# A change to a kernel

A Trainium2 kernel in raw Bass for eight cores. Each change is traced through the code before it is run; then its result is given, and at the end why.

## The inputs

From the reference program:

~~~python
kernel_name = 'mk_sandwich_d1_jaxref_r8_7ac624'
~~~

The reference program's inputs, by name, type and shape, before any split over the cores:

~~~text
L0_attn_hidden_states: float32 [4, 256, 512]
L0_attn_Wq: float32 [4096, 512]
L0_attn_Wk_down: float32 [256, 512]
L0_attn_Wv_down: float32 [256, 512]
L0_attn_Wk_up: float32 [1024, 256]
L0_attn_Wv_up: float32 [1024, 256]
L0_attn_Wo: float32 [512, 4096]
L0_ffn_gate_w: float32 [16, 512]
L0_ffn_w_gate_up: float32 [16, 256, 512]
L0_ffn_w_down: float32 [16, 512, 128]
L0_ffn_shared_w_gate_up: float32 [1024, 512]
L0_ffn_shared_w_down: float32 [512, 512]
~~~

## The kernel

This version passes the check below.

~~~python
from contextlib import ExitStack
import concourse.bass as bass
from concourse import mybir
ALU = mybir.AluOpType
ACT = mybir.ActivationFunctionType
AX_X = mybir.AxisListType.X
F32 = mybir.dt.float32
F32R = mybir.dt.float32r
P = 128
EPS = 1e-5
MASKED = -1e30
N_CORES = 8
B, S, HID = 4, 256, 512
OWN, BLOCK = 128, 64
CH = HID // P
NG, HPG, D = 8, 4, 128
LAT = 64
UPC = 2
KT = S // P
EARLY, LATE = slice(0, P), slice(P, P + S)
NE, INTER, SHARED = 16, 128, 512
N_SHARED_PAIRS = SHARED // INTER // 2
PAIRS = N_SHARED_PAIRS + NE // 2
QUARTER = 512
RAW_SLOTS, CUT_SLOTS = 6, 5
PROJECTED = [((), ())] * 2 + [((i,), (i,)) for i in range(NG - 4)] + [((NG - 4,), (NG - 4, NG - 3)), ((NG - 2,), (NG - 2,))]
def weight_stream():
    stream = [("q", 0), ("lat", 0), ("q", 1), ("k", 0), ("v", 0)]
    for i in range(NG):
        stream += [("o", j) for j in PROJECTED[i][0] + PROJECTED[i][1]]
        if i + 2 < NG:
            stream.append(("q", i + 2))
    stream += [("o", NG - 1), ("gu", 0)]
    for u in range(PAIRS):
        if u + 1 < PAIRS:
            stream.append(("gu", u + 1))
        if u >= 1:
            stream.append(("dn", u - 1))
    stream.append(("dn", PAIRS - 1))
    return list(dict.fromkeys(stream))
STREAM = weight_stream()
AT = {what: c for c, what in enumerate(STREAM)}
def quarters(c):
    return 2 if STREAM[c][0] == "dn" else 4
BY_QUARTERS = 2
def piece_quarters(c):
    return 1 if c < BY_QUARTERS else 2
WHOLE = ("k", "v")
CUT = [c for c, (what, _) in enumerate(STREAM) if what not in WHOLE]
RING_AT = {c: n for n, c in enumerate(CUT)}
PIECES = [(c, q) for c in CUT for q in range(0, quarters(c), piece_quarters(c))]
PIECE_AT = {(c, q + j): n for n, (c, q) in enumerate(PIECES) for j in range(piece_quarters(c))}
def pieces_to(what):
    return sum(c <= AT[what] for c, _ in PIECES)
TO_CUT = [("q", i + 3) for i in range(NG - 3)] + [("o", NG - 3), ("o", NG - 1), ("gu", 0)]
FFN_TO_CUT = [("gu", 3)] + [("dn", u) for u in range(1, PAIRS - 2)] + [("dn", PAIRS - 1)] * 2
WARM_START, WARM_FIRST, WARM_MIDDLE = 9, 15, 23
def build_program(nc, x, mask_in, w_q, w_lat, w_k, w_v, w_o, w_gate, w_gu, w_dn, out):
    dram = {"q": w_q, "o": w_o, "gu": w_gu, "dn": w_dn, "lat": w_lat, "k": w_k, "v": w_v}
    with ExitStack() as top:
        def sem(name):
            return top.enter_context(nc.semaphore(name))
        stages = []
        def allocators(stack):
            stages.append(stack)
            def tensor(name, shape, dt=F32):
                return stack.enter_context(nc.sbuf_tensor(name, shape, dt))
            return tensor, lambda name, shape: (tensor(f"{name}_hi", shape, F32R), tensor(f"{name}_lo", shape, F32R))
        def free():
            stages.pop().close()
        def fp(t):
            return t.bitcast(F32)
        psS = top.enter_context(nc.psum_tensor("psS", [P, 2, 512], F32))
        psT = top.enter_context(nc.psum_tensor("psT", [P, 2, 512], F32))
        psO = top.enter_context(nc.psum_tensor("psO", [P, 512], F32))
        psQ = top.enter_context(nc.psum_tensor("psQ", [P, 512], F32))
        psX = top.enter_context(nc.psum_tensor("psX", [P, 512], F32))
        psW = top.enter_context(nc.psum_tensor("psW", [P, 512], F32))
        bank_x = [psT[:, 0, :], psT[:, 1, :]]
        bank_lat = [psS[:, 0, :], psS[:, 1, :], psO[:], psW[:]]
        bank_k = [psT[:, 0, :], psT[:, 1, :]]
        bank_v = [psO[:], psW[:], psW[:], psW[:]]
        bank_gu = [psS[:, 0, :], psS[:, 1, :]]
        bank_hid = [psT[:, 0, 0:2 * OWN], psT[:, 1, 0:2 * OWN]]
        bank_y = psO[:]
        bank_x1 = [psX[:, 0:2 * P], psQ[:, 0:2 * P]]
        bank_logits = psW[:, 0:NE]
        sb, cut_pair = allocators(top)
        raw = [sb(f"raw{i}", [P, 4 * QUARTER]) for i in range(RAW_SLOTS)]
        cut_hi, cut_lo = zip(*[cut_pair(f"cut{i}", [P, 4 * QUARTER]) for i in range(CUT_SLOTS)])
        ident = sb("ident", [P, P])
        neg_half = sb("neg_half", [P, 1])
        waiter = sb("waiter", [P, 2])
        mask = sb("mask", [P, P + S])
        x_own, xn_own = sb("x_own", [P, HID]), sb("xn_own", [P, HID])
        xT_hi, xT_lo = cut_pair("xT", [P, CH, S])
        bn = sb("bn", [P, 5, 6])
        mean_var = sb("mean_var", [P, 5, 2])
        veps = sb("veps", [P, 5])
        rstd = sb("rstd", [P, 5])
        shift = sb("shift", [P, 2])
        q_sb = sb("q_sb", [P, HPG * D])
        q_turned = sb("q_turned", [P, 2, HPG, BLOCK])
        smax, nmax = sb("smax", [P, 4]), sb("nmax", [P, 4])
        rsum, rinv = sb("rsum", [P, 4]), sb("rinv", [P, 4])
        w_g = sb("w_g", [P, CH, NE])
        rank = sb("rank", [P, NE])
        gate_p, left, first, second = (sb(n, [P, NE]) for n in ("gate_p", "left", "first", "second"))
        comb = sb("comb", [P, NE])
        top1, top2, low_rank = (sb(n, [P, 1]) for n in ("top1", "top2", "low_rank"))
        tmax, tsum, tinv = (sb(n, [P, 1]) for n in ("tmax", "tsum", "tinv"))
        sb, cut_pair = allocators(ExitStack())
        lat = sb("lat", [P, 2, 2 * UPC, S])[:, :, 0:UPC, :]
        x_other, xn_other = sb("x_other", [P, HID]), sb("xn_other", [P, HID])
        free()
        sb, cut_pair = allocators(ExitStack())
        o_cut = {slot: cut_pair(f"o{slot}", [P, HPG, OWN]) for slot in (1, 2, 0)}
        o_hi, o_lo = zip(*[o_cut[slot] for slot in range(3)])
        pT = sb("pT", [P, 3 * 2 * P])
        probs = sb("probs", [P, 2, P + S])
        k_t = sb("k_t", [P, NG, S])
        v_t = sb("v_t", [P, KT, NG * D])
        free()
        sb, cut_pair = allocators(ExitStack())
        x1 = sb("x1", [P, HID])
        x1T = sb("x1T", [P, CH, OWN])
        y_mid = sb("y_mid", [P, HID])
        silu = sb("silu", [P, 2, 2 * INTER])
        hid = sb("hid", [P, 2, 2 * INTER])
        hid_hi, hid_lo = cut_pair("hid", [P, 2, 2 * OWN])
        free()
        x_in, xn = (x_own, x_other), (xn_own, xn_other)
        x_landed = [sem(f"x_landed{i}") for i in range(2)]
        mask_landed = sem("mask_landed")
        gate_landed = sem("gate_landed")
        first_landed = [[sem(f"first_landed{c}_{q}") for q in range(4)] for c in range(BY_QUARTERS)]
        raw_landed = [sem(f"raw_landed{i}") for i in range(RAW_SLOTS)]
        out_stored = sem("out_stored")
        const_step, consts_ready = sem("const_step"), sem("consts_ready")
        hi_done, cut_done = sem("hi_done"), sem("cut_done")
        stat_step, veps_done, rstd_done = sem("stat_step"), sem("veps_done"), sem("rstd_done")
        normed = sem("normed")
        turn_mm, xT_hi_done, xT_lo_done = sem("turn_mm"), sem("xT_hi_done"), sem("xT_lo_done")
        lat_mm, lat_even_done, lat_odd_done = sem("lat_mm"), sem("lat_even_done"), sem("lat_odd_done")
        k_mm, k_done = sem("k_mm"), sem("k_done")
        v_mm, v_done = sem("v_mm"), sem("v_done")
        q_mm, q_sb_done, qT_mm = sem("q_mm"), sem("q_sb_done"), sem("qT_mm")
        q_done = sem("q_done")
        score_mm, score_max, nmax_done = sem("score_mm"), sem("score_max"), sem("nmax_done")
        exp_done, rinv_done, prob_done = sem("exp_done"), sem("rinv_done"), sem("prob_done")
        pT_mm, pT_done = sem("pT_mm"), sem("pT_done")
        o_mm, o_hi_done, o_lo_done = sem("o_mm"), sem("o_hi_done"), sem("o_lo_done")
        w_mm = sem("w_mm")
        x1_added, x1_shifted = sem("x1_added"), sem("x1_shifted")
        x1T_done, router_mm, router_exp, router_step = sem("x1T_done"), sem("router_mm"), sem("router_exp"), sem("router_step")
        gu_mm, silu_done, hid_done = sem("gu_mm"), sem("silu_done"), sem("hid_done")
        hT_mm, hid_hi_done, hid_lo_done = sem("hT_mm"), sem("hid_hi_done"), sem("hid_lo_done")
        d_mm = sem("d_mm")
        y_centred, y_added = sem("y_centred"), sem("y_added")
        def landed(c, q):
            if c < len(first_landed):
                return first_landed[c][q], 16
            slot = c % RAW_SLOTS
            return raw_landed[slot], 16 * (c // RAW_SLOTS + (slot >= len(first_landed)))
        def used_up(c):
            what, i = STREAM[c]
            return {"q": (q_mm, i + 1), "lat": (lat_mm, 4), "k": (k_mm, NG), "v": (v_mm, 4), "o": (w_mm, i + 1),
                    "gu": (gu_mm, i + 1), "dn": (d_mm, i + 1)}[what]
        def is_cut(c, q):
            return cut_done, PIECE_AT[c, q] + 1
        def raw_piece(c, q):
            return raw[c % RAW_SLOTS][:, q * QUARTER:(q + piece_quarters(c)) * QUARTER]
        def cut_piece(slots, c, q):
            return slots[RING_AT[c] % CUT_SLOTS][:, q * QUARTER:(q + piece_quarters(c)) * QUARTER]
        def lat_view(bank, e):
            return bank[LAT * e:LAT * e + LAT, 0:S].rearrange("p (t a c r) -> p r a c t", a=2, c=UPC, r=2)
        X0, X1, A, R, Y = range(5)
        STAT_STEPS = 2
        block = top.enter_context(nc.Block())
        @block.sync
        def _(sp):
            def chunk(c):
                before = c - RAW_SLOTS
                if before >= 0 and STREAM[before][0] in WHOLE:
                    sp.wait_ge(*used_up(before))
                elif before >= 0:
                    sp.wait_ge(cut_done, sum(k <= before for k, _ in PIECES))
                what, i = STREAM[c]
                cols = quarters(c) * QUARTER
                slot = c % RAW_SLOTS
                sp.dma_start(raw[slot][:, 0:cols], dram[what][i]).then_inc(raw_landed[slot], 16)
            sp.dma_start(x_in[0][:], x[0:P]).then_inc(x_landed[0], 16)
            for c in range(len(first_landed)):
                for q in range(4):
                    at = slice(q * QUARTER, (q + 1) * QUARTER)
                    sp.dma_start(raw[c][:, at], dram[STREAM[c][0]][0][:, at]).then_inc(first_landed[c][q], 16)
                    if c == 0 and q == 0:
                        sp.dma_start(x_in[1][:], x[P:2 * P]).then_inc(x_landed[1], 16)
            for c in range(len(first_landed), len(STREAM)):
                chunk(c)
                if c == AT["k", 0]:
                    sp.dma_start(mask[:], mask_in).then_inc(mask_landed, 16)
                if c == RAW_SLOTS:
                    sp.dma_start(w_g[:], w_gate.rearrange("p (c e) -> p c e", c=CH)).then_inc(gate_landed, 16)
            sp.wait_ge(y_added, 1)
            sp.dma_start(out[:, 0:HID // 2], xn[0][:, 0:HID // 2]).then_inc(out_stored, 16)
            sp.wait_ge(out_stored, 32)
        @block.gpsimd
        def _(pool):
            nc.gpsimd.memset(ident[:], 0.0).then_inc(const_step, 1)
            nc.gpsimd.memset(neg_half[:], -0.5).then_inc(const_step, 1)
            pool.wait_ge(const_step, 2)
            nc.gpsimd.affine_select(out=ident[:], in_=ident[:], compare_op=ALU.not_equal, fill=1.0, base=0,
                                    pattern=[[-1, P]], channel_multiplier=1).then_inc(consts_ready, 1)
            def deviation(row):
                pool.wait_ge(veps_done, row + 1)
                nc.gpsimd.tensor_tensor(rstd[:, row:row + 1], veps[:, row:row + 1], neg_half[:],
                                        ALU.pow).then_inc(rstd_done, 1)
            for row in (X0, X1, A, R, Y):
                deviation(row)
        @block.tensor
        def _(pe):
            def three(dst, hi_l, lo_l, hi_r, lo_r, start, stop):
                nc.tensor.matmul(dst, hi_l, hi_r, start=start, stop=False)
                nc.tensor.matmul(dst, hi_l, lo_r, start=False, stop=False)
                return nc.tensor.matmul(dst, lo_l, hi_r, start=False, stop=stop)
            def three_each(dst, pairs, low_ready, start, stop):
                for n, (hi_l, _, (hi_r, lo_r)) in enumerate(pairs):
                    nc.tensor.matmul(dst, hi_l, hi_r, start=start and n == 0, stop=False)
                    nc.tensor.matmul(dst, hi_l, lo_r, start=False, stop=False)
                pe.wait_ge(*low_ready)
                for n, (_, lo_l, (hi_r, _)) in enumerate(pairs):
                    mm = nc.tensor.matmul(dst, lo_l, hi_r, start=False, stop=stop and n == len(pairs) - 1)
                return mm
            def weights(c, cols):
                pe.wait_ge(*is_cut(c, cols.start // QUARTER))
                slot = RING_AT[c] % CUT_SLOTS
                return cut_hi[slot][:, cols], cut_lo[slot][:, cols]
            def whole(c, cols):
                pe.wait_ge(*landed(c, 0))
                return raw[c % RAW_SLOTS][:, cols]
            def keep_warm(n):
                for _ in range(n):
                    nc.tensor.matmul(psX[:, 0:P], ident[:], ident[:], start=True, stop=True)
            def turn_x(t):
                for c in range(CH):
                    if t == 0 and c % 2 == 0:
                        pe.wait_ge(normed, 1 + c // 2)
                    if t == 1 and c == 0:
                        pe.wait_ge(normed, 3)
                    mm = nc.tensor.transpose(bank_x[t][:, c * P:(c + 1) * P], xn[t][:, c * P:(c + 1) * P], ident[:])
                mm.then_inc(turn_mm, 1)
            def queries(g, chs=range(CH)):
                if g:
                    pe.wait_ge(q_sb_done, g)
                if g in (2, 3):
                    pe.wait_ge(k_done, 2 * g + 2)
                pe.wait_ge(xT_hi_done, 1)
                for c in chs:
                    term = (xT_hi[:, c, 0:OWN], xT_lo[:, c, 0:OWN],
                            weights(AT["q", g], slice(c * QUARTER, (c + 1) * QUARTER)))
                    mm = three_each(psQ[:], [term], (xT_lo_done, 1), c == 0, c == CH - 1)
                    if c == CH - 1:
                        mm.then_inc(q_mm, 1)
            def turn_queries(g):
                pe.wait_ge(q_sb_done, g + 1)
                if g:
                    pe.wait_ge(q_done, g)
                for h in range(HPG):
                    mm = nc.tensor.transpose(psX[:, h * P:(h + 1) * P], q_sb[:, h * D:(h + 1) * D], ident[:])
                mm.then_inc(qT_mm, 1)
            def latents():
                pe.wait_ge(xT_lo_done, 2)
                for c, j in [(c, j) for js in ((0, 1), (2, 3)) for c in range(CH) for j in js]:
                    hi, lo = weights(AT["lat", 0], slice(c * QUARTER + j * P, c * QUARTER + (j + 1) * P))
                    mm = three(bank_lat[j][:, 0:S], hi, lo, xT_hi[:, c, :], xT_lo[:, c, :], c == 0, c == CH - 1)
                    if c == CH - 1:
                        mm.then_inc(lat_mm, 1)
            def latents_ready():
                pe.wait_ge(lat_even_done, 8)
                pe.wait_ge(lat_odd_done, 8)
            def keys(g, bank):
                for c in range(UPC):
                    at = c * NG * D + g * D
                    mm = nc.tensor.matmul(bank, whole(AT["k", 0], slice(at, at + D)), lat[:, 0, c, :],
                                          start=c == 0, stop=c == UPC - 1)
                mm.then_inc(k_mm, 1)
            def early_keys(g):
                latents_ready()
                if g >= 2:
                    pe.wait_ge(k_done, g - 1)
                keys(g, bank_k[g % 2][:, 0:S])
            def late_keys(g):
                pe.wait_ge(q_sb_done, g // 2)
                for j in range(2):
                    keys(g + j, psQ[:, j * S:(j + 1) * S])
            def values(n):
                t, half = n % 2, n // 2
                if n >= 2:
                    pe.wait_ge(v_done, n)
                for c in range(UPC):
                    at = c * NG * D + half * QUARTER
                    mm = nc.tensor.matmul(bank_v[n], lat[:, 1, c, t * P:(t + 1) * P],
                                          whole(AT["v", 0], slice(at, at + QUARTER)), start=c == 0, stop=c == UPC - 1)
                mm.then_inc(v_mm, 1)
            def scores(g):
                pe.wait_ge(q_done, g + 1)
                pe.wait_ge(k_done, g + 1)
                if g:
                    pe.wait_ge(score_max, 4 * g)
                for pair in range(2):
                    heads = slice(2 * pair, 2 * pair + 2)
                    nc.tensor.matmul(psS[:, pair, EARLY], q_turned[:, 0, heads, :], k_t[:, g, 0:P], start=True, stop=True)
                    nc.tensor.matmul(psS[:, pair, LATE], q_turned[:, 1, heads, :], k_t[:, g, :], start=True,
                                     stop=True).then_inc(score_mm, 1)
            def turn_probs(g):
                pe.wait_ge(prob_done, 4 * g + 4)
                if g:
                    pe.wait_ge(pT_done, g)
                else:
                    pe.wait_ge(k_done, 4)
                for pair in range(2):
                    to = pair * P
                    nc.tensor.transpose(psT[:, 0, to:to + P], probs[:, pair, 0:P], ident[:])
                    nc.tensor.transpose(psT[:, 0, 2 * P + to:3 * P + to], probs[:, pair, P:2 * P], ident[:])
                    mm = nc.tensor.transpose(psT[:, 1, to:to + P], probs[:, pair, 2 * P:3 * P], ident[:])
                mm.then_inc(pT_mm, 1)
            def attend(g):
                pe.wait_ge(pT_done, g + 1)
                if g:
                    pe.wait_ge(o_lo_done, g)
                if g % 4 == 0:
                    pe.wait_ge(v_done, 2 * (g // 4) + 2)
                at = slice(g * D, (g + 1) * D)
                nc.tensor.matmul(psO[:], v_t[:, 0, at], pT[:, 0:4 * P], start=True, stop=False)
                nc.tensor.matmul(psO[:, 2 * P:4 * P], v_t[:, 1, at], pT[:, 4 * P:6 * P], start=False,
                                 stop=True).then_inc(o_mm, 1)
            def project(g, heads):
                pe.wait_ge(o_hi_done, g + 1)
                if g == 0:
                    pe.wait_ge(v_done, 4)
                mm = three_each(psW[:], [(o_hi[g % 3][:, h, :], o_lo[g % 3][:, h, :],
                                          weights(AT["o", g], slice(h * QUARTER, (h + 1) * QUARTER))) for h in heads],
                                (o_lo_done, g + 1), g == 0 and 0 in heads, g == NG - 1 and HPG - 1 in heads)
                if HPG - 1 in heads:
                    mm.then_inc(w_mm, 1)
            pe.wait_ge(consts_ready, 1)
            keep_warm(WARM_START)
            turn_x(0)
            keep_warm(WARM_FIRST)
            queries(0, (0, 1))
            turn_x(1)
            queries(0, (2, 3))
            latents()
            turn_queries(0)
            queries(1)
            early_keys(0)
            scores(0)
            early_keys(1)
            early_keys(2)
            values(0)
            early_keys(3)
            values(1)
            turn_queries(1)
            for i in range(NG):
                before, behind = PROJECTED[i]
                turn_probs(i)
                if i < 2:
                    late_keys(2 * i + 4)
                for g in before:
                    project(g, (0, 1))
                if i + 1 < NG:
                    scores(i + 1)
                attend(i)
                if i + 2 < NG:
                    queries(i + 2)
                if i < 2:
                    values(i + 2)
                for g in behind:
                    project(g, (2, 3) if g in before else range(HPG))
                if i + 2 < NG:
                    turn_queries(i + 2)
            project(NG - 1, range(HPG))
            keep_warm(WARM_MIDDLE)
            def turn_x1():
                for c in range(CH):
                    if c % 2 == 0:
                        pe.wait_ge(normed, 4 + c // 2)
                    mm = nc.tensor.transpose(bank_x1[c // 2][:, c % 2 * P:(c % 2 + 1) * P], xn[0][:, c * P:(c + 1) * P],
                                             ident[:])
                    if c % 2:
                        mm.then_inc(turn_mm, 1)
            def gate_up(u, chs):
                pe.wait_ge(xT_hi_done, 3 + chs[-1] // 2)
                if u >= 2:
                    pe.wait_ge(hid_done, u - 1)
                for cs in (chs,) if u == 0 else [(c,) for c in chs]:
                    terms = [(xT_hi[:, c, 0:OWN], xT_lo[:, c, 0:OWN],
                              weights(AT["gu", u], slice(c * QUARTER, (c + 1) * QUARTER))) for c in cs]
                    mm = three_each(bank_gu[u % 2], terms, (xT_lo_done, 3 + cs[-1] // 2), 0 in cs, CH - 1 in cs)
                if CH - 1 in chs:
                    mm.then_inc(gu_mm, 1)
            def logits():
                pe.wait_ge(x1T_done, 2)
                pe.wait_ge(gate_landed, 16)
                for c in range(CH):
                    mm = nc.tensor.matmul(bank_logits, x1T[:, c, :], w_g[:, c, :], start=c == 0, stop=c == CH - 1)
                mm.then_inc(router_mm, 1)
            def turn_hidden(u):
                pe.wait_ge(hid_done, u + 1)
                if u >= 2:
                    pe.wait_ge(hid_lo_done, u - 1)
                for j in range(2):
                    mm = nc.tensor.transpose(bank_hid[u % 2][:, j * OWN:(j + 1) * OWN],
                                             hid[:, u % 2, j * INTER:(j + 1) * INTER], ident[:])
                mm.then_inc(hT_mm, 1)
            def down(u):
                pe.wait_ge(hid_hi_done, u + 1)
                ats = [slice(j * OWN, (j + 1) * OWN) for j in range(2)]
                for js in ((0, 1),) if u == PAIRS - 1 else ((0,), (1,)):
                    terms = [(hid_hi[:, u % 2, ats[j]], hid_lo[:, u % 2, ats[j]],
                              weights(AT["dn", u], slice(j * QUARTER, (j + 1) * QUARTER))) for j in js]
                    mm = three_each(bank_y, terms, (hid_lo_done, u + 1), u == 0 and 0 in js, u == PAIRS - 1 and 1 in js)
                mm.then_inc(d_mm, 1)
            turn_x1()
            gate_up(0, (0, 1))
            logits()
            gate_up(0, (2, 3))
            for u in range(PAIRS):
                if u + 1 < PAIRS:
                    gate_up(u + 1, range(CH))
                turn_hidden(u)
                if u >= 1:
                    down(u - 1)
            down(PAIRS - 1)
        @block.vector
        def _(dve):
            n_cut, n_stat = [0], [0]
            def cut(n):
                for c, q in PIECES[n_cut[0]:n_cut[0] + n]:
                    n_cut[0] += 1
                    dve.wait_ge(hi_done, n_cut[0])
                    nc.vector.tensor_tensor(cut_piece(cut_lo, c, q), raw_piece(c, q), fp(cut_piece(cut_hi, c, q)),
                                            ALU.subtract).then_inc(cut_done, 1)
            def stats(row, src):
                nc.vector.bn_stats(bn[:, row, :], src).then_inc(stat_step, 1)
                n_stat[0] += STAT_STEPS
                dve.wait_ge(stat_step, n_stat[0] - 1)
                nc.vector.bn_aggr(mean_var[:, row, :], bn[:, row, :]).then_inc(stat_step, 1)
                dve.wait_ge(stat_step, n_stat[0])
                nc.vector.tensor_scalar(veps[:, row:row + 1], mean_var[:, row, 1:2], EPS, None,
                                        ALU.add).then_inc(veps_done, 1)
            def normalise(dst, src, row, parts):
                dve.wait_ge(rstd_done, row + 1)
                for part in range(parts):
                    at = slice(part * HID // parts, (part + 1) * HID // parts)
                    nc.vector.tensor_scalar(dst[:, at], src[:, at], mean_var[:, row, 0:1], rstd[:, row:row + 1],
                                            ALU.subtract, ALU.mult).then_inc(normed, 1)
            def low(done_hi, count, dst, src, hi, done, by=1):
                dve.wait_ge(done_hi, count)
                nc.vector.tensor_tensor(dst, src, fp(hi), ALU.subtract).then_inc(done, by)
            def xT_low(t):
                at = slice(t * P, (t + 1) * P)
                low(xT_hi_done, t + 1, xT_lo[:, :, at], bank_x[t].rearrange("p (c q) -> p c q", c=CH),
                    xT_hi[:, :, at], xT_lo_done)
            def odd_latents(j):
                dve.wait_ge(lat_mm, j + 1)
                src, head = lat_view(bank_lat[j], 1), 2 * j + 1
                for r in range(2):
                    nc.vector.tensor_copy(lat[LAT * r:LAT * r + LAT, :, :, head * 32:head * 32 + 32],
                                          src[:, r]).then_inc(lat_odd_done, 1)
            def o_low(g):
                low(o_hi_done, g + 1, o_lo[g % 3][:].rearrange("p h (e q) -> p h e q", e=2),
                    psO[:].rearrange("p (e h q) -> p h e q", e=2, h=HPG),
                    o_hi[g % 3][:].rearrange("p h (e q) -> p h e q", e=2), o_lo_done)
            def row_max(g):
                for pair in range(2):
                    dve.wait_ge(score_mm, 2 * g + pair + 1)
                    nc.vector.memset(waiter[:, pair:pair + 1], 0.0)
                    for k, cols in enumerate((EARLY, LATE)):
                        i = 2 * pair + k
                        nc.vector.tensor_tensor_reduce(
                            out=probs[:, pair, cols], in0=psS[:, pair, cols], in1=mask[:, cols], scale=float(D) ** -0.5,
                            scalar=-3e38, op0=ALU.add, op1=ALU.max, accum_out=smax[:, i:i + 1]).then_inc(score_max, 1)
                dve.wait_ge(score_max, 4 * g + 4)
                nc.vector.tensor_scalar(nmax[:], smax[:], -1.0, None, ALU.mult).then_inc(nmax_done, 1)
            def normalise_probs(g):
                dve.wait_ge(exp_done, 4 * g + 4)
                nc.vector.reciprocal(rinv[:], rsum[:]).then_inc(rinv_done, 1)
                dve.wait_ge(rinv_done, g + 1)
                for i in range(4):
                    p = probs[:, i // 2, (EARLY, LATE)[i % 2]]
                    nc.vector.tensor_scalar(p, p, rinv[:, i:i + 1], None, ALU.mult).then_inc(prob_done, 1)
            for e in range(NE):
                nc.vector.memset(rank[:, e:e + 1], float(NE - e)).then_inc(router_step, 1)
            dve.wait_ge(x_landed[0], 16)
            stats(X0, x_in[0][:])
            normalise(xn[0], x_in[0], X0, 2)
            xT_low(0)
            cut(1)
            dve.wait_ge(x_landed[1], 16)
            stats(X1, x_in[1][:])
            cut(1)
            normalise(xn[1], x_in[1], X1, 1)
            cut(2)
            xT_low(1)
            cut(pieces_to(("lat", 0)) - n_cut[0])
            odd_latents(0)
            odd_latents(1)
            cut(pieces_to(("q", 1)) - n_cut[0])
            odd_latents(2)
            odd_latents(3)
            dve.wait_ge(mask_landed, 16)
            row_max(0)
            normalise_probs(0)
            cut(1)
            cut(1)
            for i in range(NG):
                todo = pieces_to(TO_CUT[i]) - n_cut[0]
                if i + 1 < NG:
                    row_max(i + 1)
                cut(min(2, todo))
                if i + 1 < NG:
                    normalise_probs(i + 1)
                o_low(i)
                cut(todo - min(2, todo))
            cut(2)
            n_router = [NE]
            def then(ins):
                n_router[0] += 1
                ins.then_inc(router_step, 1)
                dve.wait_ge(router_step, n_router[0])
            dve.wait_ge(w_mm, NG)
            stats(A, psW[:])
            dve.wait_ge(rstd_done, A + 1)
            nc.vector.scalar_tensor_tensor(out=x1[:], in0=psW[:], scalar=rstd[:, A:A + 1], in1=x_in[0][:],
                                           op0=ALU.mult, op1=ALU.add).then_inc(x1_added, 1)
            dve.wait_ge(x1_added, 1)
            stats(R, x1[:])
            nc.vector.scalar_tensor_tensor(out=shift[:, 0:1], in0=mean_var[:, A, 0:1], scalar=-1.0,
                                           in1=rstd[:, A:A + 1], op0=ALU.mult, op1=ALU.mult).then_inc(x1_added, 1)
            normalise(xn[0], x1, R, 2)
            cut(1)
            for half in range(2):
                cs = slice(2 * half, 2 * half + 2)
                low(xT_hi_done, 3 + half, xT_lo[:, cs, 0:OWN],
                    bank_x1[half].rearrange("p (c q) -> p c q", c=2), xT_hi[:, cs, 0:OWN], xT_lo_done)
            cut(2)
            def route():
                dve.wait_ge(router_mm, 1)
                then(nc.vector.tensor_reduce(tmax[:], bank_logits, AX_X, ALU.max))
                then(nc.vector.tensor_scalar(gate_p[:], bank_logits, tmax[:], None, ALU.subtract))
                dve.wait_ge(router_exp, 1)
                then(nc.vector.tensor_reduce(tsum[:], gate_p[:], AX_X, ALU.add))
                then(nc.vector.reciprocal(tinv[:], tsum[:]))
                then(nc.vector.tensor_scalar(gate_p[:], gate_p[:], tinv[:], None, ALU.mult))
            def choose(best, chosen, among):
                then(nc.vector.tensor_reduce(best[:], among[:], AX_X, ALU.max))
                then(nc.vector.scalar_tensor_tensor(out=chosen[:], in0=among[:], scalar=best[:], in1=rank[:],
                                                    op0=ALU.is_equal, op1=ALU.mult))
                then(nc.vector.tensor_reduce(low_rank[:], chosen[:], AX_X, ALU.max))
                then(nc.vector.tensor_scalar(chosen[:], rank[:], low_rank[:], None, ALU.is_equal))
            def combine():
                then(nc.vector.tensor_tensor(tsum[:], top1[:], top2[:], ALU.add))
                then(nc.vector.reciprocal(tinv[:], tsum[:]))
                then(nc.vector.tensor_tensor(first[:], first[:], second[:], ALU.add))
                then(nc.vector.scalar_tensor_tensor(out=comb[:], in0=first[:], scalar=tinv[:], in1=gate_p[:],
                                                    op0=ALU.mult, op1=ALU.mult))
            def hidden(u):
                dve.wait_ge(silu_done, u + 1)
                if u >= 2:
                    dve.wait_ge(hT_mm, u - 1)
                gate_up = bank_gu[u % 2]
                if u < N_SHARED_PAIRS:
                    nc.vector.tensor_tensor(hid[:, u % 2, :], silu[:, u % 2, :], gate_up[:, 2 * INTER:4 * INTER],
                                            ALU.mult).then_inc(hid_done, 1)
                    return
                for j in range(2):
                    e = 2 * (u - N_SHARED_PAIRS) + j
                    at = slice(j * INTER, (j + 1) * INTER)
                    last = nc.vector.scalar_tensor_tensor(
                        out=hid[:, u % 2, at], in0=silu[:, u % 2, at], scalar=comb[:, e:e + 1],
                        in1=gate_up[:, (2 + j) * INTER:(3 + j) * INTER], op0=ALU.mult, op1=ALU.mult)
                last.then_inc(hid_done, 1)
            def hidden_low(u):
                low(hid_hi_done, u + 1, hid_lo[:, u % 2, :], bank_hid[u % 2], hid_hi[:, u % 2, :], hid_lo_done)
            route()
            dve.wait_ge(x1_added, 2)
            nc.vector.tensor_scalar(x1[:], x1[:], shift[:, 0:1], None, ALU.add).then_inc(x1_shifted, 1)
            for u in range(PAIRS):
                todo = pieces_to(FFN_TO_CUT[u]) - n_cut[0]
                if u < PAIRS - 1:
                    hidden(u)
                ahead = todo if u >= PAIRS - 2 else (todo + 1) // 2
                cut(ahead)
                if u == PAIRS - 2:
                    hidden(u + 1)
                if u == 0:
                    choose(top1, first, gate_p)
                hidden_low(u)
                if u == N_SHARED_PAIRS - 1:
                    then(nc.vector.scalar_tensor_tensor(out=left[:], in0=first[:], scalar=-2.0, in1=gate_p[:],
                                                        op0=ALU.mult, op1=ALU.add))
                    choose(top2, second, left)
                    combine()
                    todo = ahead
                cut(todo - ahead)
            dve.wait_ge(d_mm, PAIRS)
            dve.wait_ge(x1_shifted, 1)
            stats(Y, bank_y)
            nc.vector.tensor_scalar(y_mid[:], bank_y, mean_var[:, Y, 0:1], None, ALU.subtract).then_inc(y_centred, 1)
            dve.wait_ge(y_centred, 1)
            dve.wait_ge(rstd_done, Y + 1)
            for half in range(2):
                at = slice(half * HID // 2, (half + 1) * HID // 2)
                nc.vector.scalar_tensor_tensor(out=xn[0][:, at], in0=y_mid[:, at], scalar=rstd[:, Y:Y + 1], in1=x1[:, at],
                                               op0=ALU.mult, op1=ALU.add).then_inc(y_added, 1)
        @block.scalar
        def _(act):
            n_cut = [0]
            def copy(dst, src):
                return nc.scalar.activation(dst, src, ACT.Copy)
            def cut(n):
                for c, q in PIECES[n_cut[0]:n_cut[0] + n]:
                    n_cut[0] += 1
                    act.wait_ge(*landed(c, q))
                    if RING_AT[c] >= CUT_SLOTS:
                        act.wait_ge(*used_up(CUT[RING_AT[c] - CUT_SLOTS]))
                    copy(cut_piece(cut_hi, c, q), raw_piece(c, q)).then_inc(hi_done, 1)
            def high(mm, count, dst, src, done):
                act.wait_ge(mm, count)
                copy(dst, src).then_inc(done, 1)
            def xT_high(t):
                high(turn_mm, t + 1, xT_hi[:, :, t * P:(t + 1) * P], bank_x[t].rearrange("p (c q) -> p c q", c=CH),
                     xT_hi_done)
            def even_latents(j):
                act.wait_ge(lat_mm, j + 1)
                src, head = lat_view(bank_lat[j], 0), 2 * j
                for r in range(2):
                    copy(lat[LAT * r:LAT * r + LAT, :, :, head * 32:head * 32 + 32], src[:, r]).then_inc(lat_even_done, 1)
            def k_out(g):
                act.wait_ge(k_mm, g + 1)
                copy(k_t[:, g, :], bank_k[g % 2][:, 0:S]).then_inc(k_done, 1)
            def late_k_out(g):
                act.wait_ge(k_mm, g + 2)
                two = psQ[:].rearrange("p (g k) -> p g k", g=2)
                copy(k_t[:, g:g + 2, :], two).then_inc(k_done, 2)
            def v_out(n):
                high(v_mm, n + 1, v_t[:, n % 2, n // 2 * QUARTER:(n // 2 + 1) * QUARTER], bank_v[n], v_done)
            def q_out(g):
                if g:
                    act.wait_ge(qT_mm, g)
                high(q_mm, g + 1, q_sb[:], psQ[:], q_sb_done)
            def q_turn_out(g):
                act.wait_ge(qT_mm, g + 1)
                if g:
                    act.wait_ge(score_mm, 2 * g)
                copy(q_turned[:], psX[:].rearrange("p (h e q) -> p e h q", h=HPG, e=2)).then_inc(q_done, 1)
            def exponentials(g):
                act.wait_ge(nmax_done, g + 1)
                for i in range(4):
                    p = probs[:, i // 2, (EARLY, LATE)[i % 2]]
                    nc.scalar.activation(p, p, ACT.Exp, bias=nmax[:, i:i + 1],
                                         accum_out=rsum[:, i:i + 1]).then_inc(exp_done, 1)
            def pT_out(g):
                high(pT_mm, g + 1, pT[:], psT[:].rearrange("p a b -> p (a b)")[:, 0:6 * P], pT_done)
            def o_high(g):
                if g >= 3:
                    act.wait_ge(w_mm, g - 2)
                high(o_mm, g + 1, o_hi[g % 3][:].rearrange("p h (e q) -> p h e q", e=2),
                     psO[:].rearrange("p (e h q) -> p h e q", e=2, h=HPG), o_hi_done)
            xT_high(0)
            cut(4)
            xT_high(1)
            cut(pieces_to(("lat", 0)) - n_cut[0])
            q_out(0)
            even_latents(0)
            even_latents(1)
            cut(pieces_to(("q", 1)) - n_cut[0])
            even_latents(2)
            even_latents(3)
            q_turn_out(0)
            q_out(1)
            k_out(0)
            k_out(1)
            exponentials(0)
            k_out(2)
            v_out(0)
            k_out(3)
            cut(1)
            v_out(1)
            q_turn_out(1)
            cut(1)
            for i in range(NG):
                todo = pieces_to(TO_CUT[i]) - n_cut[0]
                pT_out(i)
                if i < 2:
                    late_k_out(2 * i + 4)
                cut(min(2, todo))
                if i + 1 < NG:
                    exponentials(i + 1)
                o_high(i)
                if i + 2 < NG:
                    q_out(i + 2)
                if i < 2:
                    v_out(i + 2)
                cut(todo - min(2, todo))
                if i + 2 < NG:
                    q_turn_out(i + 2)
            cut(4)
            def silu_gate(u):
                act.wait_ge(gu_mm, u + 1)
                if u >= 2:
                    act.wait_ge(hid_done, u - 1)
                nc.scalar.activation(silu[:, u % 2, :], bank_gu[u % 2][:, 0:2 * INTER], ACT.Silu).then_inc(silu_done, 1)
            def hidden_high(u):
                high(hT_mm, u + 1, hid_hi[:, u % 2, :], bank_hid[u % 2], hid_hi_done)
            cut(2)
            for half in range(2):
                high(turn_mm, 3 + half, xT_hi[:, 2 * half:2 * half + 2, 0:OWN],
                     bank_x1[half].rearrange("p (c q) -> p c q", c=2), xT_hi_done)
            for half in range(2):
                high(xT_lo_done, 3 + half, x1T[:, 2 * half:2 * half + 2, :],
                     bank_x1[half].rearrange("p (c q) -> p c q", c=2), x1T_done)
            act.wait_ge(router_step, NE + 2)
            nc.scalar.activation(gate_p[:], gate_p[:], ACT.Exp).then_inc(router_exp, 1)
            for u in range(PAIRS):
                todo = pieces_to(FFN_TO_CUT[u]) - n_cut[0]
                if u < PAIRS - 1:
                    silu_gate(u)
                ahead = todo if u >= PAIRS - 2 else (todo + 1) // 2
                cut(ahead)
                if u == PAIRS - 2:
                    silu_gate(u + 1)
                hidden_high(u)
                cut(todo - ahead)
            act.wait_ge(y_added, 2)
            act.dma_start(out[:, HID // 2:], xn[0][:, HID // 2:]).then_inc(out_stored, 16)
def owned_blocks(half):
    return (0, 3, 1, 2) if half == 0 else (1, 2, 0, 3)
def causal_mask(half):
    import numpy as np
    tokens = np.concatenate([np.arange(b * BLOCK, (b + 1) * BLOCK) for b in owned_blocks(half)])
    octets = tokens[::8] // 8
    key_at = (np.arange(NG)[:, None] * (S // 8) + octets[None, :]).reshape(S)
    early = np.where(key_at[None, 0:P] <= tokens[0:BLOCK, None], 0.0, MASKED)
    late = np.where(key_at[None, :] <= tokens[BLOCK:OWN, None], 0.0, MASKED)
    one = np.concatenate([early, late], axis=1)
    return np.concatenate([one, one], axis=0).astype(np.float32)
def kernel(L0_attn_hidden_states, L0_attn_Wq, L0_attn_Wk_down, L0_attn_Wv_down, L0_attn_Wk_up, L0_attn_Wv_up,
           L0_attn_Wo, L0_ffn_gate_w, L0_ffn_w_gate_up, L0_ffn_w_down, L0_ffn_shared_w_gate_up,
           L0_ffn_shared_w_down):
    import numpy as np
    import concourse.bacc as bacc
    from concourse.bass_utils import run_bass_kernel_spmd
    c = np.ascontiguousarray
    x = np.asarray(L0_attn_hidden_states)
    w_q = np.asarray(L0_attn_Wq).reshape(NG, HPG * D, CH, P).transpose(0, 3, 2, 1).reshape(NG, P, CH * HPG * D)
    w_o = np.asarray(L0_attn_Wo).reshape(HID, NG, HPG, D).transpose(1, 3, 2, 0).reshape(NG, P, HPG * HID)
    down_k = np.asarray(L0_attn_Wk_down).reshape(NG, LAT // 2, HID)
    down_v = np.asarray(L0_attn_Wv_down).reshape(NG, LAT // 2, HID)
    w_lat = np.concatenate([down_k, down_v], axis=1).reshape(NG * LAT, CH, P).transpose(2, 1, 0).reshape(1, P, CH * HID)
    w_k, w_v = (np.asarray(w).reshape(NG * D, UPC, P).transpose(2, 1, 0).reshape(1, P, UPC * NG * D)
                for w in (L0_attn_Wk_up, L0_attn_Wv_up))
    shared = np.asarray(L0_ffn_shared_w_gate_up).reshape(2, 2 * N_SHARED_PAIRS, INTER, HID).transpose(1, 0, 2, 3)
    routed = np.asarray(L0_ffn_w_gate_up).reshape(NE, 2, INTER, HID)
    w_gu = np.concatenate([shared, routed], axis=0).reshape(PAIRS, 2, 2, INTER, CH, P)
    w_gu = w_gu.transpose(0, 5, 4, 2, 1, 3).reshape(PAIRS, P, CH * 4 * INTER)
    shared = np.asarray(L0_ffn_shared_w_down).reshape(HID, 2 * N_SHARED_PAIRS, INTER).transpose(1, 2, 0)
    routed = np.asarray(L0_ffn_w_down).transpose(0, 2, 1)
    w_dn = np.concatenate([shared, routed], axis=0).reshape(PAIRS, 2, INTER, HID)
    w_dn = w_dn.transpose(0, 2, 1, 3).reshape(PAIRS, P, 2 * HID)
    w_gate = np.asarray(L0_ffn_gate_w).reshape(NE, CH, P).transpose(2, 1, 0).reshape(P, CH * NE)
    weights = {"w_q": c(w_q), "w_lat": c(w_lat), "w_k": c(w_k), "w_v": c(w_v), "w_o": c(w_o), "w_gate": c(w_gate),
               "w_gu": c(w_gu), "w_dn": c(w_dn)}
    masks = [causal_mask(half) for half in range(2)]
    cores = []
    for core in range(N_CORES):
        batch, half = core // 2, core % 2
        rows = np.concatenate([x[batch, b * BLOCK:(b + 1) * BLOCK] for b in owned_blocks(half)], axis=0)
        cores.append({"x": c(rows), "causal": masks[half], **weights})
    nc = bacc.Bacc("TRN2", target_bir_lowering=False, num_devices=1)
    args = [nc.dram_tensor(n, a.shape, mybir.dt.from_np(a.dtype), kind="ExternalInput").ap()
            for n, a in cores[0].items()]
    args.append(nc.dram_tensor("out", (OWN, HID), F32, kind="ExternalOutput").ap())
    build_program(nc, *args)
    r = run_bass_kernel_spmd(nc, cores, core_ids=list(range(N_CORES)))
    out = np.empty((B, S, HID), np.float32)
    for core in range(N_CORES):
        batch, half = core // 2, core % 2
        for i, b in enumerate(owned_blocks(half)[:2]):
            out[batch, b * BLOCK:(b + 1) * BLOCK] = r.results[core]["out"][i * BLOCK:(i + 1) * BLOCK]
    return out
~~~

## The check

Each version is built for the chip and then run in the instruction-level simulator with its race detector on. The run must end, and the outputs must be finite and agree with the reference within bounds. A version can fail by a data race, a semaphore race, a deadlock, NaN or inf, wrong values, a read of memory that it has not written, or a refusal by the build. The simulator fills memory that was never written with NaN and refuses most reads of bytes that still belong to an earlier tile.

## Change 1, to the kernel above

~~~diff
--- before.py
+++ after.py
@@ -45,8 +45,8 @@
 BY_QUARTERS = 2
 def piece_quarters(c):
     return 1 if c < BY_QUARTERS else 2
-WHOLE = ("k", "v")
-CUT = [c for c, (what, _) in enumerate(STREAM) if what not in WHOLE]
+WHOLE = [("q", 0), ("k", 0), ("v", 0)]
+CUT = [c for c, what in enumerate(STREAM) if what not in WHOLE]
 RING_AT = {c: n for n, c in enumerate(CUT)}
 PIECES = [(c, q) for c in CUT for q in range(0, quarters(c), piece_quarters(c))]
 PIECE_AT = {(c, q + j): n for n, (c, q) in enumerate(PIECES) for j in range(piece_quarters(c))}
@@ -112,6 +112,7 @@
         sb, cut_pair = allocators(ExitStack())
         lat = sb("lat", [P, 2, 2 * UPC, S])[:, :, 0:UPC, :]
         x_other, xn_other = sb("x_other", [P, HID]), sb("xn_other", [P, HID])
+        xT = sb("xT", [P, CH, OWN])
         free()
         sb, cut_pair = allocators(ExitStack())
         o_cut = {slot: cut_pair(f"o{slot}", [P, HPG, OWN]) for slot in (1, 2, 0)}
@@ -140,7 +141,7 @@
         hi_done, cut_done = sem("hi_done"), sem("cut_done")
         stat_step, veps_done, rstd_done = sem("stat_step"), sem("veps_done"), sem("rstd_done")
         normed = sem("normed")
-        turn_mm, xT_hi_done, xT_lo_done = sem("turn_mm"), sem("xT_hi_done"), sem("xT_lo_done")
+        turn_mm, xT_done, xT_hi_done, xT_lo_done = sem("turn_mm"), sem("xT_done"), sem("xT_hi_done"), sem("xT_lo_done")
         lat_mm, lat_even_done, lat_odd_done = sem("lat_mm"), sem("lat_even_done"), sem("lat_odd_done")
         k_mm, k_done = sem("k_mm"), sem("k_done")
         v_mm, v_done = sem("v_mm"), sem("v_done")
@@ -181,7 +182,7 @@
         def _(sp):
             def chunk(c):
                 before = c - RAW_SLOTS
-                if before >= 0 and STREAM[before][0] in WHOLE:
+                if before >= 0 and STREAM[before] in WHOLE:
                     sp.wait_ge(*used_up(before))
                 elif before >= 0:
                     sp.wait_ge(cut_done, sum(k <= before for k, _ in PIECES))
@@ -237,7 +238,7 @@
                 slot = RING_AT[c] % CUT_SLOTS
                 return cut_hi[slot][:, cols], cut_lo[slot][:, cols]
             def whole(c, cols):
-                pe.wait_ge(*landed(c, 0))
+                pe.wait_ge(*landed(c, cols.start // QUARTER))
                 return raw[c % RAW_SLOTS][:, cols]
             def keep_warm(n):
                 for _ in range(n):
@@ -260,6 +261,13 @@
                     term = (xT_hi[:, c, 0:OWN], xT_lo[:, c, 0:OWN],
                             weights(AT["q", g], slice(c * QUARTER, (c + 1) * QUARTER)))
                     mm = three_each(psQ[:], [term], (xT_lo_done, 1), c == 0, c == CH - 1)
+                    if c == CH - 1:
+                        mm.then_inc(q_mm, 1)
+            def first_queries(chs):
+                pe.wait_ge(xT_done, 1)
+                for c in chs:
+                    mm = nc.tensor.matmul(psQ[:], xT[:, c, :], whole(AT["q", 0], slice(c * QUARTER, (c + 1) * QUARTER)),
+                                          start=c == 0, stop=c == CH - 1)
                     if c == CH - 1:
                         mm.then_inc(q_mm, 1)
             def turn_queries(g):
@@ -348,9 +356,9 @@
             keep_warm(WARM_START)
             turn_x(0)
             keep_warm(WARM_FIRST)
-            queries(0, (0, 1))
+            first_queries((0, 1))
             turn_x(1)
-            queries(0, (2, 3))
+            first_queries((2, 3))
             latents()
             turn_queries(0)
             queries(1)
@@ -496,13 +504,12 @@
             dve.wait_ge(x_landed[0], 16)
             stats(X0, x_in[0][:])
             normalise(xn[0], x_in[0], X0, 2)
+            dve.wait_ge(turn_mm, 1)
+            nc.vector.tensor_copy(xT[:], bank_x[0].rearrange("p (c q) -> p c q", c=CH)).then_inc(xT_done, 1)
             xT_low(0)
-            cut(1)
             dve.wait_ge(x_landed[1], 16)
             stats(X1, x_in[1][:])
-            cut(1)
             normalise(xn[1], x_in[1], X1, 1)
-            cut(2)
             xT_low(1)
             cut(pieces_to(("lat", 0)) - n_cut[0])
             odd_latents(0)
@@ -670,7 +677,6 @@
                 high(o_mm, g + 1, o_hi[g % 3][:].rearrange("p h (e q) -> p h e q", e=2),
                      psO[:].rearrange("p (e h q) -> p h e q", e=2, h=HPG), o_hi_done)
             xT_high(0)
-            cut(4)
             xT_high(1)
             cut(pieces_to(("lat", 0)) - n_cut[0])
             q_out(0)
~~~

### Trace

1. The diff, in order.
   - `WHOLE` becomes a list of pairs and takes in `("q", 0)`. `CUT`, `RING_AT`, `PIECES` and `PIECE_AT` follow.
   - `xT`, [128, 4, 128] fp32, is added to the stage of `lat`.
   - Semaphore `xT_done` is added.
   - `chunk` tests `STREAM[before] in WHOLE`.
   - `whole` waits on the quarter of `cols.start`.
   - `first_queries` writes psQ from `xT` and raw slot 0 and increments `q_mm`. It replaces the two `queries(0, ...)` calls.
   - DVE waits `turn_mm` 1 and copies `bank_x[0]` (psT bank 0) to `xT`. It drops `cut(1)`, `cut(1)`, `cut(2)`.
   - ACT drops `cut(4)`.

2. Stream and cut counts. The stream starts q0, lat, q1, k, v, q2, q3, o0, q4. `CUT` is now chunks 1, 2, 5, 6, 7, 8, and so on. lat has four one-quarter pieces and q1 has two. `pieces_to(("lat", 0))` is 4, so both engines cut 4, then 2 for q1, then `cut(1)` twice for q2. The removed cuts are 1+1+2 = 4 on DVE and 4 on ACT, exactly q0's pieces. Every later target falls by the same 4, so `hi_done` and `cut_done` stay in step to the last piece.

3. Cut ring. lat takes slot 0, q1 slot 1, q2 slot 2, q3 slot 3, o0 slot 4, and q4 has `RING_AT` 5, slot 0 again. ACT waits `used_up(CUT[0])`, which is (`lat_mm`, 4), before overwriting. o0 needs no wait because slot 4 is fresh. Later trips keep the distance of five, so the last `dn` chunk also waits on the chunk five cuts earlier. No ring slot is reused early.

4. Raw ring. Can chunk 6 overwrite q0 while the PE still reads it? For c = 6, `before` is 0 and `STREAM[0]` is in `WHOLE`, so SP waits (`q_mm`, 1). That increment sits on the c = 3 matmul, the last reader of raw0. Chunk 7 waits `cut_done` >= 4, all of lat. Chunks 9 and 10 wait on `k_mm` 8 and `v_mm` 4 as before. These waits close it.

5. Landing waits. `whole(0, cols)` with c = 0..3 waits `first_landed[0][c]` >= 16, one semaphore per quarter, each fed by one DMA. For k and v the chunk index is 3 or 4, where `landed` ignores q. No intermediate DMA count is relied on.

6. Space and overlap for `xT`. In its stage, `lat` takes bytes 0 to 8192 relative to the stage base, `x_other` to 10240, `xn_other` to 12288, `xT` to 14336. The attention stage is larger (12288 for the o pairs, 3072 `pT`, 3072 `probs`, 8192 `k_t`, 8192 `v_t`), so the peak does not grow. `xT` overlaps `pT` at 12288 to 15360. `pT_out(0)` waits `pT_mm` 1, which the PE raises long after `first_queries`; ACT has also waited `q_mm` 1 in `q_out(0)`. In the FFN stage those bytes are `hid_lo`, later still. No bytes of `xT` are lost while needed.

7. First matmuls. Stationary `xT[:, c, :]` is 128 by 128 fp32 and moving is 512 fp32 columns into psQ, one bank. `values` already uses fp32 operands of that shape. start is on c = 0 and stop on c = 3; `turn_x(1)` between them writes psT bank 1, not psQ, so the accumulation bits of psQ stand. `xT_done` 1 is raised by the copy that writes all of `xT`, and `pe.wait_ge(xT_done, 1)` precedes the read. The value is x times Wq in full fp32, so the numbers hold.

8. Progress. DVE waits `turn_mm` 1, raised by `turn_x(0)` after `normed` 2, both supplied earlier. It raises `xT_done`; the PE does c = 0, 1 and then needs `normed` 3. DVE reaches that after `xT_low(0)`, needing `xT_hi_done` 1 from ACT, which needs only `turn_mm` 1. ACT `xT_high(1)` needs `turn_mm` 2 and then cuts lat; latents wait on `xT_lo_done` 2. The chain has no cycle.

9. Readers of psT bank 0 around the new copy. The added lines are `dve.wait_ge(turn_mm, 1)` and `nc.vector.tensor_copy(xT[:], bank_x[0]...)`. On ACT, `xT_high(0)` expands to `act.wait_ge(mm, count)` with (`turn_mm`, 1), then a Copy from `bank_x[0]` to `xT_hi[:, :, 0:128]`. Both engines are released by one increment, and both read 128 partitions by 512 fp32 columns of the same 2 KiB bank. Does anything order them? ACT's Copy waits on neither `xT_done` nor any DVE count. DVE waits on `xT_hi_done` only in `xT_low(0)`, after the new copy. `xT_high(0)` is ACT's first instruction, so nothing earlier delays it. Nothing orders the pair.

10. Does read against read matter? The Trainium skill's PSUM page says two different engines on one bank and 32-partition quadrant at once raise a collision, a ScalarE read with a VectorE read included, and that colliding readers mostly get wrong data. All four quadrants are shared here.

11. How neighbouring code treats this hazard. `even_latents` and `odd_latents` share a bank unordered, but read partitions 0 to 63 and 64 to 127, separate quadrants. `x1T` is copied by ACT only after `xT_lo_done` 3 + half, which puts it behind DVE's read of `bank_x1[half]`. `hidden` waits `silu_done` before reading the gate bank. The new copy has neither a quadrant split nor such a wait.

12. Later writers of the bank. `early_keys(0)` writes psT bank 0 after `lat_odd_done` 8, and DVE issues those copies after `xT_low(0)`, whose increments follow the new read. The PE against that read is closed.

13. Weighing. Counts, rings, bytes, values and progress hold. What remains is the unordered ACT and DVE pair on psT bank 0, released by the same `turn_mm` increment near the start, so overlap is expected on practically every schedule. The forecast is a PSUM bank conflict reported as a data race, at the first `xT` copy.

Verdict before the run: it fails with a data race (chance of passing: 7 in 100).

### Result

The version failed with a data race.

~~~text
PsumBankConflict: PSUM bank conflict (core 0): Activation READ(psT) and the earlier DVE READ(psT) both use PSUM bank 2, partitions 0-31, and nothing orders them: the earlier instruction is DVE instruction #22 and engine Activation is only synchronized with DVE instructions through #21.
Prior Instruction I-1270 : DVE TensorCopy wait:S[turn_mm]>=1 out=[dt.float32@xT_set:[[512, 128], [1, 512]]] in=[dt.float32@psT_set:[[1024, 128], [1, 512]]]  update:S[xT_done]++1
Current Instruction I-1709 : ACT Activation wait:S[turn_mm]>=1 out=[dt.float32r@xT_hi_set:[[1024, 128], [256, 4], [1, 128]]] in=[dt.float32@psT_set:[[1024, 128], [1, 512]], 0, 1, 0] func=ActivationFunctionType.Copy  update:S[xT_hi_done]++1
~~~

## Trying a fix

Step 9 found this: Activation I-1709, `xT_high(0)`, reads psT bank 2 unordered with DVE I-1270, the new copy; both wait only `turn_mm` 1, and DVE is known through #21, not #22. ACT must wait `xT_done` 1, keeping the copy that `first_queries` needs first.

~~~diff
--- before.py
+++ after.py
@@ -677,4 +677,5 @@
                 high(o_mm, g + 1, o_hi[g % 3][:].rearrange("p h (e q) -> p h e q", e=2),
                      psO[:].rearrange("p (e h q) -> p h e q", e=2, h=HPG), o_hi_done)
+            act.wait_ge(xT_done, 1)
             xT_high(0)
             xT_high(1)
~~~

The wait puts ACT's read behind DVE's completed copy, and `xT_low(0)` already waits `xT_hi_done` 1, so the three reads of `bank_x[0]` run in turn. The copy needs only `turn_mm` 1 and nothing from ACT, so no cycle forms. No byte or cut count moves. The remaining risk is a fault hidden behind this one, in the fp32 first queries, the shifted cut ring or the reuse of raw slot 0; the recount of each holds. Chance of passing: 93 in 100.

The patched version passed the check.

The pass confirms that `act.wait_ge(xT_done, 1)` orders the two reads and that no second fault showed in the simulator; the patched version was not run on a chip. The patch cures the fault and keeps every line of the change. It gives up the overlap of the copy with `xT_high(0)`, which now starts after it. The recount of the rings and raw slot 0 was not tested apart. Where the fix text says "psT bank 2", the bank is PSUM bank 2 in the message, which is bank 0 of `psT`.

## Why change 1 failed

The deciding rule comes from the Trainium skill's PSUM page and the message: two engines may not use one bank and quadrant unordered, and reads against reads count. `xT_high(0)` also stands in the passing kernel, where `xT_low(0)`, with its wait for `xT_hi_done` 1, was DVE's first read of the bank and so stayed behind ACT's.

A chip would be harmed whenever the reads overlap: the skill page gives `PSUM_COLLISION` and mostly wrong data for colliding readers. Not run on a chip.

The trace in hindsight. The forecast was right. Step 9 decided it, by finding that both reads are released by `turn_mm` 1 with nothing between them, and step 10 supplied the read-against-read rule.

One statement in step 9 is false: "DVE waits on `xT_hi_done` only in `xT_low(0)`". DVE also waits for it in `xT_low(1)` (count 2) and in the FFN `low` calls (counts 3 and 4). All come after the new copy, so the finding stands.

The result settles that the pair is unordered. Step 13's "overlap is expected on practically every schedule" was an estimate of timing, and the detector's report does not measure it. The patched version's pass supports the counts, ring slots, overlap and values of steps 2 to 8 in the simulator.

To carry over. When a change adds an access to a PSUM bank that another engine also uses, a read beside a read included, check whether they share a quadrant, and if so look for a wait, or a chain of waits, that puts one after the other's completion; a shared wait on the producer's semaphore leaves ScalarE and VectorE reads of one bank and quadrant unordered.
